# A change to a kernel

A Trainium2 kernel in Tile for eight cores. Each change is traced through the code before it is run; then its result is given, and at the end why.

## The inputs

From the reference program:

~~~python
kernel_name = 'mk_pixart_seq_d2_seqx_r4_8d52cf'
~~~

The reference program's inputs, by name, type and shape, before any split over the cores:

~~~text
x: bfloat16 [2, 1024, 256]
ctx_1024: bfloat16 [2, 154, 256]
cond_1024: bfloat16 [2, 256]
L0_xcond_Wq: bfloat16 [256, 256]
L0_xcond_bq: bfloat16 [256]
L0_xcond_Wkv: bfloat16 [256, 512]
L0_xcond_bkv: bfloat16 [512]
L0_xcond_Wp: bfloat16 [256, 256]
L0_xcond_bp: bfloat16 [256]
L0_xcond_Wss_q: bfloat16 [256, 512]
L0_xcond_bss_q: bfloat16 [512]
L0_xcond_Wss_kv: bfloat16 [256, 512]
L0_xcond_bss_kv: bfloat16 [512]
L1_xcond_ln_gamma: bfloat16 [256]
L1_xcond_ln_beta: bfloat16 [256]
L1_xcond_Wq: bfloat16 [256, 256]
L1_xcond_Wk: bfloat16 [256, 256]
L1_xcond_Wv: bfloat16 [256, 256]
L1_xcond_router_W: bfloat16 [768, 3]
L1_xcond_router_b: bfloat16 [3]
L1_xcond_e_w1: bfloat16 [3, 768, 512]
L1_xcond_e_b1: bfloat16 [3, 512]
L1_xcond_e_w2: bfloat16 [3, 512, 256]
L1_xcond_e_b2: bfloat16 [3, 256]
L1_xcond_gate_w1: bfloat16 [768, 256]
L1_xcond_gate_b1: bfloat16 [256]
L1_xcond_gate_w2: bfloat16 [256, 256]
L1_xcond_gate_b2: bfloat16 [256]
L1_xcond_out_w: bfloat16 [256, 256]
L1_xcond_out_b: bfloat16 [256]
~~~

## The kernel

This version passes the check below. Parts that the changes do not touch are left out, as marked.

~~~python
from contextlib import ExitStack
from concourse import bass, mybir
from concourse.libnrt import get_dma_mask_from_physical, ArmIdentity
from concourse.replica_groups import logical_to_physical_core_id
BF = mybir.dt.bfloat16
F32 = mybir.dt.float32
ACT = mybir.ActivationFunctionType
ALU = mybir.AluOpType
AX = mybir.AxisListType
EPS = 1e-5
NK, NR, HK = 154, 26, 77
def input_shard_spec():
    return {
        "x": ("core_a", ("core_b", "hbm"), None),
        "ctx_1024": ("core_a", None, None),
        "cond_1024": ("core_a", None),
    }
def kernel(tc, ins, outs):
    nc = tc.nc
    out = outs[0]
    x_d = ins["x"][0]
    ctx_d = ins["ctx_1024"][0]
    cond_d = ins["cond_1024"]
    I0 = {k[len("L0_xcond_"):]: v for k, v in ins.items() if k.startswith("L0_xcond_")}
    I1 = {k[len("L1_xcond_"):]: v for k, v in ins.items() if k.startswith("L1_xcond_")}
    with ExitStack() as es:
        cp = es.enter_context(tc.sbuf_pool(name="const", bufs=1))
        wk = es.enter_context(tc.sbuf_pool(name="work", bufs=2))
        pp = es.enter_context(tc.psum_pool(name="ps", bufs=3))
        def ct(shape, dt, name):
            return cp.tile(shape, dt, name=name)
        def pmm(shape, dt=F32):
            return pp.tile(shape, dt, name="mm", tag="mm", bufs=5)
        def psc():
            return pp.tile([128, 4, 128], F32, name="sc", tag="sc", bufs=3)
        V, A, P, T = nc.vector, nc.scalar, nc.gpsimd, nc.tensor
        def rows(v, n):
            return v.rearrange("(r c) -> r c", c=128)
        xt = ct([128, 2, 256], BF, "xt")
        ctx = ct([HK, 2, 256], BF, "ctx")
        rowsA = ct([10, 128], BF, "rowsA")
        rowsB = ct([20, 128], BF, "rowsB")
        brow = ct([128, 1920], BF, "brow")
        rW = ct([128, 6, 3], BF, "rW")
        WA = ct([128, 4096], BF, "WA")
        P.dma_start(out=rowsA[0:2, :], in_=rows(cond_d[0], 2))
        P.dma_start(out=rowsA[6:10, :], in_=rows(I0["bss_kv"], 4))
        nc.sync.dma_start(out=ctx[:], in_=ctx_d.rearrange("(p j) c -> p j c", j=2))
        nc.sync.dma_start(out=xt[:], in_=x_d.rearrange("(t p) c -> p t c", p=128))
        def wload(src, name, kt, n, at=None):
            t = ct([128, kt, n], BF, name) if at is None else WA[:, at:at + kt * n].rearrange("p (k n) -> p k n", k=kt)
            nc.sync.dma_start(out=t if at is not None else t[:], in_=src.rearrange("(k p) n -> p k n", p=128))
            return t
        def rload(t, r, v, n):
            nc.sync.dma_start(out=t[r:r + n, :], in_=rows(v, n))
        def brload(c, v, eng=None):
            (eng or nc.sync).dma_start(out=brow[0:1, c:c + v.shape[0]], in_=v.rearrange("(o n) -> o n", o=1))
        ident = ct([128, 128], BF, "ident")
# ... lines 59 to 61 left out
        ones = ct([128, 128], BF, "ones")
# ... lines 63 to 80 left out
        V.memset(ebase[:], 2.718281828459045)
        rload(rowsA, 2, I0["bss_q"], 4)
        Wsskv = wload(I0["Wss_kv"], "Wsskv", 2, 512, 0)
        Wkv = wload(I0["Wkv"], "Wkv", 2, 512, 2048)
        Wssq = wload(I0["Wss_q"], "Wssq", 2, 512, 1024)
        rload(rowsB, 0, I0["bq"], 2)
        Wq0 = wload(I0["Wq"], "Wq0", 2, 256, 3072)
        Wk1 = wload(I1["Wk"], "Wk1", 2, 256, 3584)
        brload(1664, I0["bkv"][256:512])
        Wq1 = wload(I1["Wq"], "Wq1", 2, 256)
        Wv1 = wload(I1["Wv"], "Wv1", 2, 256)
        Wp = wload(I0["Wp"], "Wp", 2, 256)
        Gw1 = wload(I1["gate_w1"], "Gw1", 6, 256)
        brload(1024, I0["bp"])
        rload(rowsB, 2, I1["ln_gamma"], 2)
        W1 = [wload(I1["e_w1"][0], "W1_0", 6, 512)]
        rload(rowsB, 4, I1["ln_beta"], 2)
        rload(rowsB, 6, I1["gate_b1"], 2)
        nc.sync.dma_start(out=rowsB[8:20, :], in_=I1["e_b1"].rearrange("e (r c) -> (e r) c", c=128))
        W1.append(wload(I1["e_w1"][1], "W1_1", 6, 512))
        nc.sync.dma_start(out=rW[:], in_=I1["router_W"].rearrange("(k p) n -> p k n", p=128))
        W1.append(wload(I1["e_w1"][2], "W1_2", 6, 512))
        Gw2 = wload(I1["gate_w2"], "Gw2", 2, 256)
        W2 = ct([128, 12, 256], BF, "W2")
        nc.sync.dma_start(out=W2[:], in_=I1["e_w2"].rearrange("e (k p) n -> p (e k) n", p=128))
        Wo = wload(I1["out_w"], "Wo", 2, 256)
        P.affine_select(out=ident[:], in_=ident[:], pattern=[[-1, 128]], compare_op=ALU.is_equal, fill=0.0, base=0, channel_multiplier=1)
        P.affine_select(out=mask8[:], in_=mask8[:], pattern=[[-16, 8]], compare_op=ALU.is_ge, fill=0.0, base=0, channel_multiplier=1)
        mhalf = ct([128, 2], F32, "mhalf")
        P.memset(mhalf[:], -0.5)
        P.affine_select(out=mask8[:], in_=mask8[:], pattern=[[16, 8]], compare_op=ALU.is_ge, fill=0.0, base=15, channel_multiplier=-1)
        P.affine_select(out=blk[:], in_=blk[:], pattern=[[-32, 4]], compare_op=ALU.is_ge, fill=0.0, base=0, channel_multiplier=1)
        P.affine_select(out=blk[:], in_=blk[:], pattern=[[32, 4]], compare_op=ALU.is_ge, fill=0.0, base=NR - 1, channel_multiplier=-1)
        xkvR = ct([128, 2, 4, 32], BF, "xkvR")
        P.memset(xkvR[:], 0.0)
        krem = ct([128, 2, 8, 32], BF, "krem")
        vrem = ct([128, 4, 4, 17], BF, "vrem")
        P.memset(krem[:], 0.0)
        fl = [None]
        def fill(n, w=256):
            if fl[0] is None:
                fl[0] = pp.tile([128, 512], F32, name="fl", tag="sc", bufs=3)
            for _ in range(n):
                T.matmul(fl[0][:, 0:w], lhsT=ones[:], rhs=zt[:, 0:w], start=True, stop=True)
        def ln_stat(src, i, mv, n):
            V.bn_stats(out=st9[:n, i, 0:6], in_=src)
            V.bn_aggr(out=mv, in_=st9[:n, i, :])
        def ln_apply(dst, src, mv, rs, i, n):
            V.tensor_scalar(out=dst, in0=src, scalar1=mv[:n, i, 0:1], scalar2=rs[:n, i:i + 1], op0=ALU.subtract, op1=ALU.mult)
        mask128 = ct([128, 8, 128], BF, "mask128")
        kT = ct([128, 2, NK], BF, "kT")
        km = ct([128, 2, 8, 128], BF, "km")
        def mk_mask(j):
            if j < 4:
                A.activation(mask128[:, j, :], ones[:], ACT.Copy, scale=mask8[:, j:j + 1])
            else:
                P.tensor_scalar(out=mask128[:, j, :], in0=ones[:], scalar1=mask8[:, j:j + 1], scalar2=1.0, op0=ALU.mult, op1=ALU.mult)
        def mk_km(hg):
            m, q = hg // 2, hg % 2
            V.tensor_tensor(out=km[:, m, q * 4:q * 4 + 4, :], in0=kT[:, m, 0:128].unsqueeze(1).to_broadcast([128, 4, 128]), in1=mask128[:, q * 4:q * 4 + 4, :], op=ALU.mult)
# ... lines 141 to 155 left out
        qT = ct([128, 2, 256], BF, "qT")
        def mod_mm(W):
            pss = pmm([128, 4])
            for m in range(4):
                for k in range(2):
                    T.matmul(pss[:, m:m + 1], lhsT=W[:, k, m * 128:(m + 1) * 128], rhs=su[:, k:k + 1], start=(k == 0), stop=(k == 1))
            return pss
        def mod_add(w, pss):
            V.scalar_tensor_tensor(out=ss[:, w, :], in0=pss[:], scalar=0.5, in1=colsA[:, 2 + w * 4:6 + w * 4], op0=ALU.mult, op1=ALU.add)
        def front():
# ... lines 166 to 217 left out
            pX = [pp.tile([128, 256], BF, name="pX", tag="sc", bufs=3) for _ in range(2)]
# ... lines 219 to 228 left out
            fill(1)
            pQ = [pmm([128, 256]) for _ in range(2)]
            for m in range(2):
                for k in range(2):
                    T.matmul(pQ[m][:], lhsT=Wq0[:, k, m * 128:(m + 1) * 128], rhs=xqT[:, k, :], start=(k == 0), stop=(k == 1))
            V.tensor_scalar(out=qT[:, 0, :], in0=pQ[0][:], scalar1=colsB[:, 0:1], scalar2=None, op0=ALU.add)
            A.activation(qT[:, 1, :], pQ[1][:], ACT.Identity, bias=colsB[:, 1:2])
            pV = pmm([128, 256])
            for k in range(2):
                T.matmul(pV[:], lhsT=xkvT[:, k, 0:128], rhs=Wkv[:, k, 256:512], start=(k == 0), stop=False)
            T.matmul(pV[:], lhsT=ones[:], rhs=brow[:, 1664:1920], start=False, stop=True)
            A.copy(vext[:, :, 0:16], pV[:].rearrange("p (h d) -> p h d", d=16))
            for m in range(2):
                P.tensor_tensor(out=krem[:, m, :, 0:NR], in0=kT[:, m, 128:NK].unsqueeze(1).to_broadcast([128, 8, NR]), in1=mask8[:].unsqueeze(2).to_broadcast([128, 8, NR]), op=ALU.mult)
            P.tensor_copy(vrem[:, :, :, 16], blk[:].unsqueeze(1).to_broadcast([128, 4, 4]))
            P.tensor_copy(anch[:], colsA[:, 0:2])
            brload(1536, I1["router_b"], P)
            brload(768, I1["gate_b2"], P)
            brload(0, I1["e_b2"].rearrange("e h -> (e h)"), P)
            brload(1280, I1["out_b"], P)
            fl[0] = None
        ops = []
        NOW = {"T": 16.5, "A": 17.0, "V": 16.45, "P": 18.7}
        class Bank:
            def __init__(self, shape, dt=F32, tag="mm"):
                self.shape, self.dt, self.tag, self.tile, self.left, self.end = shape, dt, tag, None, 0, 0.0
            def __getitem__(self, key):
                if self.tile is None:
                    self.tile = pp.tile(self.shape, self.dt, name="b" + self.tag, tag=self.tag, bufs=SLOTS[self.tag])
                return self.tile[key]
        SLOTS = {"sc": 3, "mm": 5}
        class Op:
            pass
        def op(eng, dur, fn, deps=(), banks=(), rel=0.0):
            o = Op()
            o.eng, o.dur, o.fn, o.deps, o.banks, o.rel, o.end, o.prio = eng, dur / 1000, fn, [d for d in deps if d], list(banks), rel, None, 0.0
            for b in o.banks:
                b.left += 1
            ops.append(o)
            return o
        def lat(a, b):
            if a.eng == b.eng:
                return 0.13 if a.eng in "VP" else (0.0 if a.eng == "T" else 0.08)
            return 0.17
        def schedule():
            for o in reversed(ops):
                o.prio += o.dur
                for d in o.deps:
                    d.prio = max(d.prio, o.prio + lat(d, o))
            free, used, todo, order = dict(NOW), {"sc": [], "mm": []}, list(ops), []
            live = {"sc": 0, "mm": 0}
            freed = {"sc": [0.0] * 3, "mm": [0.0] * 5}
            opened = set()
            while todo:
                best = {}
                for o in todo:
                    if any(d.end is None for d in o.deps):
                        continue
                    st = max([free[o.eng], o.rel] + [d.end + lat(d, o) for d in o.deps])
                    ok = True
                    for b in o.banks:
                        if b not in opened:
                            if not freed[b.tag]:
                                ok = False
                                break
                            st = max(st, min(freed[b.tag]) + 0.17)
                    if ok:
                        best.setdefault(o.eng, []).append((st, o))
                pick = None
                for eng, c in best.items():
                    st, o = min(c, key=lambda x: x[0])
                    for st2, o2 in sorted(c, key=lambda x: -x[1].prio):
                        if o2.prio > o.prio + 0.3 and st2 < st + 0.7 * o.dur or st2 <= st + 0.05 and o2.prio > o.prio:
                            st, o = st2, o2
                            break
                    if pick is None or st < pick[0]:
                        pick = (st, o)
                st, o = pick
                o.end = st + o.dur
                free[o.eng] = o.end
                for b in o.banks:
                    if b not in opened:
                        opened.add(b)
                        freed[b.tag].remove(min(freed[b.tag]))
                    b.left -= 1
                    b.end = max(b.end, o.end)
                    if b.left == 0:
                        freed[b.tag].append(b.end)
                todo.remove(o)
                order.append((st, len(order), o))
            for _, _, o in sorted(order, key=lambda x: x[:2]):
                o.fn()
        def mmv(out, l, r, start, stop):
            T.matmul(out, lhsT=l, rhs=r, start=start, stop=stop, skip_group_check=True)
        C = 0.52
        PT = ct([128, 2, 16, 128], BF, "PT")
        PR = ct([128, 2, 4, 128], BF, "PR")
        K1T = ct([128, 2, NK], BF, "K1T")
        WqT = ct([128, 2, 2, 128], BF, "WqT")
        G = ct([128, 2, NK], BF, "G")
        V1 = ct([HK, 2, 256], BF, "V1")
        hb = ct([128, 14], BF, "hb")
        hbF = ct([128, 14], F32, "hbF")
        nxT = ct([128, 2, 256], BF, "nxT")
        x1 = ct([128, 2, 256], F32, "x1")
        OT = ct([128, 2, 256], BF, "OT")
        evT = ct([128, 2, 256], BF, "evT")
        pr = ct([128, 2, 3], F32, "pr")
        hT = ct([128, 2, 14, 128], BF, "hT")
        g = ct([128, 2, 256], F32, "g")
        tg = ct([128, 2, 256], F32, "tg")
        mine = [ct([128, 256], BF, f"mine{t}") for t in range(2)]
        toks = [slice(0, 128), slice(128, 256)]
        pO = [Bank([128, 16, 17]) for _ in range(2)]
        kmo = [None] + [op("V", 335, lambda hg=hg: mk_km(hg)) for hg in range(1, 4)]
        bV2 = Bank([128, 256])
        def f_v2():
            for k in range(2):
                mmv(bV2[:], xkvR[:, k, :, :], Wkv[:, k, 256:512], k == 0, False)
            mmv(bV2[:], ones[:], brow[:, 1664:1920], False, True)
        def f_vrem():
            V.tensor_tensor(out=vrem[:, :, :, 0:16], in0=bV2[:].rearrange("p (g j d) -> p g j d", g=4, j=4), in1=blk[:].unsqueeze(1).unsqueeze(3).to_broadcast([128, 4, 4, 16]), op=ALU.mult)
        v2o = op("T", 400, f_v2, banks=[bV2])
        vrem_o = op("V", 335, f_vrem, [v2o], [bV2])
        pvs = [None, None]
        prev_s = prev_e = None
        for i in range(10):
            t, hg = i // 5, i % 5
            b = Bank([128, 4, 128], tag="sc")
            def f_s(b=b, t=t, hg=hg):
                for j in range(4):
                    if hg < 4:
                        mmv(b[:, j, :], km[:, hg // 2, (hg % 2) * 4 + j, :], qT[:, hg // 2, toks[t]], True, True)
                    else:
                        mmv(b[:, j, :], krem[:, j // 2, (j % 2) * 4:(j % 2) * 4 + 4, :], qT[:, j // 2, toks[t]], True, True)
            def f_e(b=b, t=t, hg=hg):
                A.activation(PT[:, t, hg * 4:hg * 4 + 4, :] if hg < 4 else PR[:, t], b[:], ACT.Exp, scale=0.25)
            def f_pv(t=t, hg=hg):
                for j in range(4):
                    if hg < 4:
                        h = hg * 4 + j
                        mmv(pO[t][:, h, :], PT[:, t, h, :], vext[:, h, :], h == 0, False)
                    else:
                        mmv(pO[t][:, j * 4:j * 4 + 4, :], PR[:, t, j, :], vrem[:, j], False, j == 3)
            so = op("T", 270, f_s, [prev_s, kmo[hg] if hg < 4 else None], [b])
            eo = op("A", 478, f_e, [so, prev_e], [b])
            pvs[t] = op("T", 75 if hg < 4 else 145, f_pv, [eo, pvs[t], vrem_o if hg == 4 else None], [pO[t]])
# ... lines 376 to 379 left out
        def f_k1():
            for m in range(2):
                for k in range(2):
                    mmv(bK1[:, m, :], Wk1[:, k, m * 128:(m + 1) * 128], ctxT[:, k, :], k == 0, k == 1)
        def f_w():
            for h in range(2):
                for f in range(2):
                    T.transpose(bW[:, h, f, :], Wq1[:, f, h * 128:(h + 1) * 128], ident[:])
        def f_g():
            for f in range(2):
                for h in range(2):
                    mmv(bG[:, f, :], WqT[:, h, f, :], K1T[:, h, :], h == 0, h == 1)
        def f_v1(j):
            for k in range(2):
                mmv(bV1[j][:HK], ctxT[:, k, j * HK:(j + 1) * HK], Wv1[:, k, :], k == 0, k == 1)
        o = op("T", 320, f_k1, banks=[bK1])
        k1o = op("V", 385, lambda: V.tensor_copy(K1T[:], bK1[:]), [o], [bK1])
        o = op("T", 266, f_w, banks=[bW])
        wqo = op("V", 331, lambda: V.tensor_copy(WqT[:], bW[:]), [o], [bW])
        o = op("T", 320, f_g, [k1o, wqo], [bG])
        go = op("V", 385, lambda: V.tensor_scalar(out=G[:], in0=bG[:], scalar1=1.0 / 16, scalar2=None, op0=ALU.mult), [o], [bG])
# ... lines 401 to 403 left out
            v1o.append(op("V", 331, lambda j=j: V.tensor_copy(V1[:, j, :], bV1[j][:HK]), [o], [bV1[j]]))
        o = op("T", 30, lambda: T.transpose(bB[:], rowsB[:], ident[0:20, 0:20]), banks=[bB], rel=20.6)
        cbo = op("V", 85, lambda: V.tensor_copy(colsB[:, 2:20], bB[:, 2:20]), [o], [bB])
        def w1(i, k):
            if i < 2:
                return Gw1[:, k, i * 128:(i + 1) * 128]
            return W1[(i - 2) // 4][:, k, ((i - 2) % 4) * 128:((i - 2) % 4 + 1) * 128]
        WREL = [19.6, 22.6, 24.0, 25.2]
        HREL = [22.6, 24.0, 25.2, 25.2]
        bA = Bank([128, 14])
        bH = Bank([14, 128], BF)
        def f_anch(r):
            for i in r:
                for k in range(2):
                    T.matmul(bA[:, i:i + 1], lhsT=w1(i, 4 + k), rhs=anch[:, k:k + 1], start=(k == 0), stop=(k == 1))
        o = None
        for q, r in enumerate((range(2), range(2, 6), range(6, 10), range(10, 14))):
            o = op("T", 52 * len(r), lambda r=r: f_anch(r), [o], [bA], rel=WREL[q])
        o = hbfo = op("V", 83, lambda: V.tensor_tensor(out=hbF[:], in0=bA[:], in1=colsB[:, 6:20], op=ALU.add), [o, cbo], [bA])
        o = op("P", 130, lambda: P.tensor_copy(hb[:], hbF[:]), [o])
        o = op("T", 70, lambda: T.transpose(bH[:], hb[:], ident[:]), [o], [bH])
        hbo = op("V", 131, lambda: V.tensor_copy(hbT[0:14, :], bH[:]), [o], [bH])
        nxo, evo, x1o, exps = [None] * 2, [None] * 2, [None] * 2, [None] * 2
        def post(t):
            tok = toks[t]
            rD = wk.tile([128, 16], F32, name="rD")
            O = wk.tile([128, 256], BF, name="O")
            mv = wk.tile([128, 1, 2], F32, name="mvn")
            rs = wk.tile([128, 1], F32, name="rsn")
            n1 = wk.tile([128, 256], BF, name="n1")
            nm = wk.tile([128, 1], F32, name="nm")
            P1 = wk.tile([128, NK], BF, name="P1")
            d1 = wk.tile([128, 1], F32, name="d1")
            P1T = wk.tile([HK, 2, 128], BF, name="P1T")
            px, bT = Bank([128, 256]), Bank([128, 2, 128], BF)
            bN = [Bank([128, 128], BF) for _ in range(2)]
            bS, bP = Bank([128, NK]), Bank([128, 2, 128], BF)
            bE = [Bank([128, 128]) for _ in range(2)]
            o = op("V", 165, lambda: V.reciprocal(rD[:], pO[t][:, :, 16]), [pvs[t]], [pO[t]])
            oo = op("V", 335, lambda: V.tensor_tensor(out=O[:].rearrange("p (h d) -> p h d", d=16), in0=pO[t][:, :, 0:16], in1=rD[:].unsqueeze(2).to_broadcast([128, 16, 16]), op=ALU.mult), [o], [pO[t]])
            def f_x():
                mmv(px[:], ident[:], xt[:, t, :], True, False)
                mmv(px[:], ones[:], brow[:, 1024:1280], False, False)
            xo = op("T", 266, f_x, [o], [px], rel=20.0)
            def f_t(src, dst):
                for m in range(2):
                    T.transpose(dst[:, m, :], src[:, m * 128:(m + 1) * 128], ident[:])
            o = op("T", 133, lambda: f_t(O, bT), [oo], [bT])
            o = op("V", 198, lambda: V.tensor_copy(OT[:, :, tok], bT[:]), [o], [bT])
            def f_wp():
                for k in range(2):
                    mmv(px[:], OT[:, k, tok], Wp[:, k, :], False, k == 1)
            o = op("T", 266, f_wp, [o, xo], [px])
            st = op("V", 331, lambda: V.bn_stats(out=st9[:, 4 + t, 0:6], in_=px[:]), [o], [px])
            ag = op("V", 78, lambda: V.bn_aggr(out=mv[:, 0, :], in_=st9[:, 4 + t, :]), [st])
            po = op("P", 505, lambda: P.tensor_tensor(out=rs[:], in0=mv[:, :, 1], in1=mhalf[:, 0:1], op=ALU.pow), [ag])
            x1o[t] = op("A", 264, lambda: A.copy(x1[:, t, :], px[:]), [st], [px])
            o = op("V", 323, lambda: ln_apply(n1[:], x1[:, t, :], mv, rs, 0, 128), [po, x1o[t]])
            n0 = op("T", 66, lambda: T.transpose(bN[0][:], n1[:, 0:128], ident[:]), [o], [bN[0]])
            n1o = op("T", 66, lambda: T.transpose(bN[1][:], n1[:, 128:256], ident[:]), [o], [bN[1]])
            a = op("V", 252, lambda: V.tensor_scalar(out=nxT[:, 0, tok], in0=bN[0][:], scalar1=colsB[:, 2:3], scalar2=colsB[:, 4:5], op0=ALU.mult, op1=ALU.add), [n0, cbo], [bN[0]])
            b = op("A", 344, lambda: A.activation(nxT[:, 1, tok], bN[1][:], ACT.Identity, scale=colsB[:, 3:4], bias=colsB[:, 5:6]), [n1o, cbo], [bN[1]])
            nxo[t] = [a, b]
            def f_s():
                for k in range(2):
                    mmv(bS[:], nxT[:, k, tok], G[:, k, :], k == 0, k == 1)
            o = op("T", 160, f_s, [a, b, go], [bS])
            o = op("V", 225, lambda: V.tensor_reduce(out=nm[:], in_=bS[:], axis=AX.X, op=ALU.max, negate=True), [o], [bS])
            exps[t] = o = op("A", 366, lambda: A.activation(P1[:], bS[:], ACT.Exp, bias=nm[:], accum_out=d1[:]), [o], [bS])
            o = op("V", 75, lambda: V.reciprocal(d1[:], d1[:]), [o])
            o = op("V", 169, lambda: V.tensor_scalar(out=P1[:], in0=P1[:], scalar1=d1[:], scalar2=None, op0=ALU.mult), [o])
            def f_p():
                for j in range(2):
                    T.transpose(bP[:HK, j, :], P1[:, j * HK:(j + 1) * HK], ident[:])
            o = op("T", 133, f_p, [o], [bP])
            po = op("V", 198, lambda: V.tensor_copy(P1T[:], bP[:HK]), [o], [bP])
            def f_ev(m):
                for j in range(2):
                    mmv(bE[m][:], V1[:, j, m * 128:(m + 1) * 128], P1T[:, j, :], j == 0, j == 1)
            e0 = op("T", 133, lambda: f_ev(0), [po] + v1o, [bE[0]])
            e1 = op("T", 133, lambda: f_ev(1), [po] + v1o, [bE[1]])
            evo[t] = [op("V", 198, lambda: V.tensor_copy(evT[:, 0, tok], bE[0][:]), [e0], [bE[0]]),
                      op("A", 158, lambda: A.copy(evT[:, 1, tok], bE[1][:]), [e1], [bE[1]])]
        post(0)
        post(1)
        swo = op("A", 1283, lambda: None, [exps[0], exps[1]])
        def comb(k, tok):
            return nxT[:, k, tok] if k < 2 else evT[:, k - 2, tok]
        pro = [None, None]
        def router(t):
            tok = toks[t]
            bR = Bank([128, 3])
            nm = wk.tile([128, 1], F32, name="nmr")
            z = wk.tile([128, 3], F32, name="zr")
            ez = wk.tile([128, 3], F32, name="ez")
            d = wk.tile([128, 1], F32, name="dr")
            def f_r():
                T.matmul(bR[:], lhsT=ones[:], rhs=brow[:, 1536:1539], start=True, stop=False)
                for k in range(2):
                    T.matmul(bR[:], lhsT=anch[:, k:k + 1].to_broadcast([128, 128]), rhs=rW[:, 4 + k, :], start=False, stop=False)
                for k in range(4):
                    T.matmul(bR[:], lhsT=comb(k, tok), rhs=rW[:, k, :], start=False, stop=(k == 3))
            o = op("T", 180, f_r, evo[t] + nxo[t], [bR], rel=25.5)
            o = op("V", 68, lambda: V.tensor_reduce(out=nm[:], in_=bR[:], axis=AX.X, op=ALU.max), [o], [bR])
            o = op("V", 128, lambda: V.tensor_scalar(out=z[:], in0=bR[:], scalar1=nm[:], scalar2=None, op0=ALU.subtract), [o], [bR])
            o = op("P", 824, lambda: P.tensor_tensor(out=ez[:], in0=ebase[:], in1=z[:], op=ALU.pow), [o])
            o = op("V", 72, lambda: V.tensor_reduce(out=d[:], in_=ez[:], axis=AX.X, op=ALU.add), [o])
            o = op("V", 75, lambda: V.reciprocal(d[:], d[:]), [o])
            pro[t] = op("V", 131, lambda: V.tensor_scalar(out=pr[:, t, :], in0=ez[:], scalar1=d[:], scalar2=None, op0=ALU.mult), [o])
        hto = {}
        ACTB = {(0, 1), (0, 2), (1, 1), (1, 0), (1, 2)}
        prev_o = prev_c = prev_a = None
        for t in range(2):
            router(t)
            for b in range(4):
                n = 4 if b < 3 else 2
                bh = Bank([128, 4, 128], tag="sc")
                def f_o(bh=bh, t=t, b=b, n=n):
                    for j in range(n):
                        for k in range(2):
                            mmv(bh[:, j, :], w1(b * 4 + j, k), comb(k, toks[t]), j == 0 and k == 0, False)
                byact = (t, b) in ACTB
                def f_c(bh=bh, t=t, b=b, n=n, byact=byact):
                    if not byact:
                        mmv(bh[:, 0:n, :], hbT[:], ident[:, b * 4:b * 4 + n].unsqueeze(2).to_broadcast([128, n, 128]), False, False)
                    for j in range(n):
                        for k in range(2, 4):
                            mmv(bh[:, j, :], w1(b * 4 + j, k), comb(k, toks[t]), False, j == n - 1 and k == 3)
                def f_a(bh=bh, t=t, b=b, n=n, byact=byact):
                    if byact:
                        for j in range(n):
                            A.activation(hT[:, t, b * 4 + j, :], bh[:, j, :], ACT.Silu, bias=hbF[:, b * 4 + j:b * 4 + j + 1])
                        return
                    A.activation(hT[:, t, b * 4:b * 4 + n, :], bh[:, 0:n, :], ACT.Silu)
                prev_o = op("T", n * 133, f_o, nxo[t] + [prev_o], [bh], rel=HREL[b])
                prev_c = op("T", n * (133 if byact else 200), f_c, evo[t] + [prev_o, prev_c, None if byact else hbo], [bh], rel=HREL[b])
                prev_a = hto[t, b] = op("A", n * 251 if byact else (478 if n == 4 else 264), f_a, [prev_c, prev_a, swo, hbfo if byact else None], [bh])
        def second(t):
            bg, bt, bo = Bank([128, 256]), Bank([128, 2, 128], BF), Bank([128, 256])
            def f_g():
                mmv(bg[:], ones[:], brow[:, 768:1024], True, False)
                for k in range(2):
                    mmv(bg[:], hT[:, t, k, :], Gw2[:, k, :], False, k == 1)
            o = op("T", 400, f_g, [hto[t, 0]], [bg], rel=27.5)
            o = op("A", 264, lambda: A.activation(tg[:, t, :], bg[:], ACT.Tanh, scale=0.5), [o], [bg])
            gob = op("P", 363, lambda: P.tensor_scalar(out=g[:, t, :], in0=tg[:, t, :], scalar1=0.5, scalar2=0.5, op0=ALU.mult, op1=ALU.add), [o])
            acc = [wk.tile([128, 256], F32 if e < 2 else BF, name=f"acc{e}") for e in range(3)]
            prev = None
            for e in range(3):
                be = Bank([128, 256])
                def f_e(be=be, e=e, ks=range(4)):
                    for k in ks:
                        if k == 0:
                            mmv(be[:], ones[:], brow[:, e * 256:(e + 1) * 256], True, False)
                        mmv(be[:], hT[:, t, 2 + 4 * e + k, :], W2[:, 4 * e + k, :], False, k == 3)
                def f_acc(be=be, e=e):
                    if e == 0:
                        V.tensor_scalar(out=acc[e][:], in0=be[:], scalar1=pr[:, t, 0:1], scalar2=None, op0=ALU.mult)
                    else:
                        V.scalar_tensor_tensor(out=acc[e][:], in0=be[:], scalar=pr[:, t, e:e + 1], in1=acc[e - 1][:], op0=ALU.mult, op1=ALU.add)
                o = op("T", 400, lambda f=f_e: f(ks=range(2)), [hto[t, e]], [be], rel=30.0)
                o = op("T", 266, lambda f=f_e: f(ks=range(2, 4)), [hto[t, e + 1], o], [be])
                prev = op("V", 396, f_acc, [o, prev, pro[t]], [be])
            def f_t():
                for m in range(2):
                    T.transpose(bt[:, m, :], acc[2][:, m * 128:(m + 1) * 128], ident[:])
            o = op("T", 133, f_t, [prev], [bt])
            rT = wk.tile([128, 2, 128], BF, name="rT")
            r = op("V", 198, lambda: V.tensor_copy(rT[:], bt[:]), [o], [bt])
            b0 = op("T", 133, lambda: mmv(bo[:], ones[:], brow[:, 1280:1536], True, False), [prev], [bo])
            def f_po():
                for k in range(2):
                    mmv(bo[:], rT[:, k, :], Wo[:, k, :], False, k == 1)
            o = op("T", 266, f_po, [r, b0], [bo], rel=30.6)
            y = wk.tile([128, 256], F32, name="y")
            o = op("V", 335, lambda: V.tensor_tensor(out=y[:], in0=bo[:], in1=g[:, t, :], op=ALU.mult), [o, gob], [bo])
            o = op("V", 335, lambda: V.tensor_tensor(out=mine[t][:], in0=y[:], in1=x1[:, t, :], op=ALU.add), [o, x1o[t]])
            o.prio = 2.5 if t == 0 else 0.0
        second(0)
        second(1)
        E = mybir.EngineType
        with tc.manual_schedule(engines={E.PE, E.Activation, E.DVE, E.Pool}):
            front()
            schedule()
        every = [WA[:, t * 2048:t * 2048 + 2048].rearrange("p (r c) -> p r c", r=8) for t in range(2)]
        with tc.collective(replica_groups=[list(range(8))], shared_outs=every, sems=2) as cc:
            for arm in tc.SwitchCoreId([mybir.EngineType.Pool], n=256):
                base = arm.logical - arm.logical % 8
                rank = arm.logical % 8
                phys = lambda r: logical_to_physical_core_id(base + r, arm.node_id_4)
                if rank:
                    dst = ArmIdentity(phys(0), n=128).pa
                    for t in range(2):
                        cc.remote_dma(every[t][:, rank, :], mine[t][:], remote_sem=cc.sems[t], pid=dst.pnc, routing_id=dst.rid, dma_engine_mask=get_dma_mask_from_physical(int(arm) % 128, phys(0)))
                else:
                    cc.wait_entry_barrier(synchronizes=every)
# ... lines 600 to 607 left out
~~~

## The check

Each version is built for the chip and then run in the instruction-level simulator with its race detector on. The run must end, and the outputs must be finite and agree with the reference within bounds. A version can fail by a data race, a semaphore race, a deadlock, NaN or inf, wrong values, a read of memory that it has not written, or a refusal by the build. The simulator fills memory that was never written with NaN and refuses most reads of bytes that still belong to an earlier tile. Tile gives a tile its slot at its first write; tiles of one tag take their slots in the order in which the code first writes them, while other ready work may be reordered; a deadlock over slots is found when the kernel is built.

## Change 1, to the kernel above

~~~diff
--- before.py
+++ after.py
@@ -1,3 +1,4 @@
+import random
 from contextlib import ExitStack
 from concourse import bass, mybir
 from concourse.libnrt import get_dma_mask_from_physical, ArmIdentity
@@ -8,6 +9,8 @@
 ALU = mybir.AluOpType
 AX = mybir.AxisListType
 EPS = 1e-5
+PLAN = (0, 0.0, 0.3)
+FLAG = lambda v: v > 0
 NK, NR, HK = 154, 26, 77
 def input_shard_spec():
     return {
@@ -40,7 +43,10 @@
         ctx = ct([HK, 2, 256], BF, "ctx")
         rowsA = ct([10, 128], BF, "rowsA")
         rowsB = ct([20, 128], BF, "rowsB")
-        brow = ct([128, 1920], BF, "brow")
+        brow = ct([128, 768], BF, "brow")
+        eb2 = ct([128, 768], BF, "eb2")
+        gb2 = ct([128, 256], BF, "gb2")
+        ob = ct([128, 256], BF, "ob")
         rW = ct([128, 6, 3], BF, "rW")
         WA = ct([128, 4096], BF, "WA")
         P.dma_start(out=rowsA[0:2, :], in_=rows(cond_d[0], 2))
@@ -86,12 +92,12 @@
         rload(rowsB, 0, I0["bq"], 2)
         Wq0 = wload(I0["Wq"], "Wq0", 2, 256, 3072)
         Wk1 = wload(I1["Wk"], "Wk1", 2, 256, 3584)
-        brload(1664, I0["bkv"][256:512])
+        brload(512, I0["bkv"][256:512])
         Wq1 = wload(I1["Wq"], "Wq1", 2, 256)
         Wv1 = wload(I1["Wv"], "Wv1", 2, 256)
         Wp = wload(I0["Wp"], "Wp", 2, 256)
         Gw1 = wload(I1["gate_w1"], "Gw1", 6, 256)
-        brload(1024, I0["bp"])
+        brload(0, I0["bp"])
         rload(rowsB, 2, I1["ln_gamma"], 2)
         W1 = [wload(I1["e_w1"][0], "W1_0", 6, 512)]
         rload(rowsB, 4, I1["ln_beta"], 2)
@@ -101,9 +107,13 @@
         nc.sync.dma_start(out=rW[:], in_=I1["router_W"].rearrange("(k p) n -> p k n", p=128))
         W1.append(wload(I1["e_w1"][2], "W1_2", 6, 512))
         Gw2 = wload(I1["gate_w2"], "Gw2", 2, 256)
+        bc = lambda v, n: v.rearrange("(o n) -> o n", o=1).to_broadcast([128, n])
+        nc.sync.dma_start(out=gb2[:], in_=bc(I1["gate_b2"], 256))
         W2 = ct([128, 12, 256], BF, "W2")
         nc.sync.dma_start(out=W2[:], in_=I1["e_w2"].rearrange("e (k p) n -> p (e k) n", p=128))
+        nc.sync.dma_start(out=eb2[:], in_=bc(I1["e_b2"].rearrange("e h -> (e h)"), 768))
         Wo = wload(I1["out_w"], "Wo", 2, 256)
+        nc.sync.dma_start(out=ob[:], in_=bc(I1["out_b"], 256))
         P.affine_select(out=ident[:], in_=ident[:], pattern=[[-1, 128]], compare_op=ALU.is_equal, fill=0.0, base=0, channel_multiplier=1)
         P.affine_select(out=mask8[:], in_=mask8[:], pattern=[[-16, 8]], compare_op=ALU.is_ge, fill=0.0, base=0, channel_multiplier=1)
         mhalf = ct([128, 2], F32, "mhalf")
@@ -236,18 +246,15 @@
             pV = pmm([128, 256])
             for k in range(2):
                 T.matmul(pV[:], lhsT=xkvT[:, k, 0:128], rhs=Wkv[:, k, 256:512], start=(k == 0), stop=False)
-            T.matmul(pV[:], lhsT=ones[:], rhs=brow[:, 1664:1920], start=False, stop=True)
+            T.matmul(pV[:], lhsT=ones[:], rhs=brow[:, 512:768], start=False, stop=True)
             A.copy(vext[:, :, 0:16], pV[:].rearrange("p (h d) -> p h d", d=16))
             for m in range(2):
                 P.tensor_tensor(out=krem[:, m, :, 0:NR], in0=kT[:, m, 128:NK].unsqueeze(1).to_broadcast([128, 8, NR]), in1=mask8[:].unsqueeze(2).to_broadcast([128, 8, NR]), op=ALU.mult)
             P.tensor_copy(vrem[:, :, :, 16], blk[:].unsqueeze(1).to_broadcast([128, 4, 4]))
             P.tensor_copy(anch[:], colsA[:, 0:2])
-            brload(1536, I1["router_b"], P)
-            brload(768, I1["gate_b2"], P)
-            brload(0, I1["e_b2"].rearrange("e h -> (e h)"), P)
-            brload(1280, I1["out_b"], P)
+            brload(256, I1["router_b"], P)
             fl[0] = None
-        ops = []
+        ops, sinks = [], []
         NOW = {"T": 16.5, "A": 17.0, "V": 16.45, "P": 18.7}
         class Bank:
             def __init__(self, shape, dt=F32, tag="mm"):
@@ -268,41 +275,56 @@
             return o
         def lat(a, b):
             if a.eng == b.eng:
-                return 0.13 if a.eng in "VP" else (0.0 if a.eng == "T" else 0.08)
-            return 0.17
-        def schedule():
+                return {"V": 0.128, "P": 0.128, "T": 0.0, "A": 0.1}[a.eng]
+            return 0.2 if a.eng == "T" else 0.18 if b.eng == "T" else 0.145
+        def plan(seed, noise, look):
+            rng = random.Random(seed)
+            for o in ops:
+                o.pr, o.end, o.p2 = o.prio, None, 0.0
             for o in reversed(ops):
-                o.prio += o.dur
+                o.pr += o.dur
                 for d in o.deps:
-                    d.prio = max(d.prio, o.prio + lat(d, o))
-            free, used, todo, order = dict(NOW), {"sc": [], "mm": []}, list(ops), []
-            live = {"sc": 0, "mm": 0}
+                    d.pr = max(d.pr, o.pr + lat(d, o))
+            for o in ops:
+                o.pr += noise * rng.gauss(0, 1)
+            left, bend = {}, {}
+            for o in ops:
+                for b in o.banks:
+                    left[b] = left.get(b, 0) + 1
+            free, todo, order = dict(NOW), list(ops), []
             freed = {"sc": [0.0] * 3, "mm": [0.0] * 5}
             opened = set()
             while todo:
                 best = {}
                 for o in todo:
-                    if any(d.end is None for d in o.deps):
+                    st = max(free[o.eng], o.rel)
+                    for d in o.deps:
+                        if d.end is None:
+                            st = None
+                            break
+                        st = max(st, d.end + lat(d, o))
+                    if st is None:
                         continue
-                    st = max([free[o.eng], o.rel] + [d.end + lat(d, o) for d in o.deps])
                     ok = True
                     for b in o.banks:
                         if b not in opened:
                             if not freed[b.tag]:
                                 ok = False
                                 break
-                            st = max(st, min(freed[b.tag]) + 0.17)
+                            st = max(st, min(freed[b.tag]) + 0.2)
                     if ok:
                         best.setdefault(o.eng, []).append((st, o))
                 pick = None
                 for eng, c in best.items():
                     st, o = min(c, key=lambda x: x[0])
-                    for st2, o2 in sorted(c, key=lambda x: -x[1].prio):
-                        if o2.prio > o.prio + 0.3 and st2 < st + 0.7 * o.dur or st2 <= st + 0.05 and o2.prio > o.prio:
+                    for st2, o2 in sorted(c, key=lambda x: -x[1].pr):
+                        if o2.pr > o.pr + 0.3 and st2 < st + look * o.dur or st2 <= st + 0.05 and o2.pr > o.pr:
                             st, o = st2, o2
                             break
                     if pick is None or st < pick[0]:
                         pick = (st, o)
+                if pick is None:
+                    return None
                 st, o = pick
                 o.end = st + o.dur
                 free[o.eng] = o.end
@@ -310,19 +332,25 @@
                     if b not in opened:
                         opened.add(b)
                         freed[b.tag].remove(min(freed[b.tag]))
-                    b.left -= 1
-                    b.end = max(b.end, o.end)
-                    if b.left == 0:
-                        freed[b.tag].append(b.end)
+                    left[b] -= 1
+                    bend[b] = max(bend.get(b, 0.0), o.end)
+                    if left[b] == 0:
+                        freed[b.tag].append(bend[b])
                 todo.remove(o)
                 order.append((st, len(order), o))
-            for _, _, o in sorted(order, key=lambda x: x[:2]):
+            order.sort(key=lambda x: x[:2])
+            return order, [o.end for o in sinks]
+        def schedule():
+            for _, _, o in plan(*PLAN)[0]:
                 o.fn()
         def mmv(out, l, r, start, stop):
             T.matmul(out, lhsT=l, rhs=r, start=start, stop=stop, skip_group_check=True)
         C = 0.52
         PT = ct([128, 2, 16, 128], BF, "PT")
         PR = ct([128, 2, 4, 128], BF, "PR")
+        okf = ct([128, 2, 32], BF, "okf")
+        bad = ct([1, 1], mybir.dt.int32, "bad")
+        cnt = ct([1, 1], F32, "cnt")
         K1T = ct([128, 2, NK], BF, "K1T")
         WqT = ct([128, 2, 2, 128], BF, "WqT")
         G = ct([128, 2, NK], BF, "G")
@@ -345,22 +373,28 @@
         def f_v2():
             for k in range(2):
                 mmv(bV2[:], xkvR[:, k, :, :], Wkv[:, k, 256:512], k == 0, False)
-            mmv(bV2[:], ones[:], brow[:, 1664:1920], False, True)
+            mmv(bV2[:], ones[:], brow[:, 512:768], False, True)
         def f_vrem():
             V.tensor_tensor(out=vrem[:, :, :, 0:16], in0=bV2[:].rearrange("p (g j d) -> p g j d", g=4, j=4), in1=blk[:].unsqueeze(1).unsqueeze(3).to_broadcast([128, 4, 4, 16]), op=ALU.mult)
         v2o = op("T", 400, f_v2, banks=[bV2])
         vrem_o = op("V", 335, f_vrem, [v2o], [bV2])
+        safe = [None]
         pvs = [None, None]
         prev_s = prev_e = None
         for i in range(10):
             t, hg = i // 5, i % 5
             b = Bank([128, 4, 128], tag="sc")
             def f_s(b=b, t=t, hg=hg):
+                last = safe[0] is None
                 for j in range(4):
                     if hg < 4:
-                        mmv(b[:, j, :], km[:, hg // 2, (hg % 2) * 4 + j, :], qT[:, hg // 2, toks[t]], True, True)
+                        mmv(b[:, j, :], km[:, hg // 2, (hg % 2) * 4 + j, :], qT[:, hg // 2, toks[t]], True, last)
+                        row = ident[:, hg * 4 + j:hg * 4 + j + 1].to_broadcast([128, 128])
                     else:
-                        mmv(b[:, j, :], krem[:, j // 2, (j % 2) * 4:(j % 2) * 4 + 4, :], qT[:, j // 2, toks[t]], True, True)
+                        mmv(b[:, j, :], krem[:, j // 2, (j % 2) * 4:(j % 2) * 4 + 4, :], qT[:, j // 2, toks[t]], True, last)
+                        row = ident[:, j * 4:j * 4 + 4].unsqueeze(2).to_broadcast([128, 4, 32])
+                    if not last:
+                        mmv(b[:, j, :], row, safe[0][:, t, :], False, True)
             def f_e(b=b, t=t, hg=hg):
                 A.activation(PT[:, t, hg * 4:hg * 4 + 4, :] if hg < 4 else PR[:, t], b[:], ACT.Exp, scale=0.25)
             def f_pv(t=t, hg=hg):
@@ -424,6 +458,7 @@
         o = op("T", 70, lambda: T.transpose(bH[:], hb[:], ident[:]), [o], [bH])
         hbo = op("V", 131, lambda: V.tensor_copy(hbT[0:14, :], bH[:]), [o], [bH])
         nxo, evo, x1o, exps = [None] * 2, [None] * 2, [None] * 2, [None] * 2
+        oks = []
         def post(t):
             tok = toks[t]
             rD = wk.tile([128, 16], F32, name="rD")
@@ -440,10 +475,12 @@
             bS, bP = Bank([128, NK]), Bank([128, 2, 128], BF)
             bE = [Bank([128, 128]) for _ in range(2)]
             o = op("V", 165, lambda: V.reciprocal(rD[:], pO[t][:, :, 16]), [pvs[t]], [pO[t]])
+            oks.append(op("P", 130, lambda: P.tensor_scalar(out=okf[:, t, 0:16], in0=rD[:], scalar1=1e-30, scalar2=None, op0=ALU.is_ge), [o]))
+            oks.append(op("P", 130, lambda: P.tensor_scalar(out=okf[:, t, 16:32], in0=rD[:], scalar1=1e30, scalar2=None, op0=ALU.is_le), [o]))
             oo = op("V", 335, lambda: V.tensor_tensor(out=O[:].rearrange("p (h d) -> p h d", d=16), in0=pO[t][:, :, 0:16], in1=rD[:].unsqueeze(2).to_broadcast([128, 16, 16]), op=ALU.mult), [o], [pO[t]])
             def f_x():
                 mmv(px[:], ident[:], xt[:, t, :], True, False)
-                mmv(px[:], ones[:], brow[:, 1024:1280], False, False)
+                mmv(px[:], ones[:], brow[:, 0:256], False, False)
             xo = op("T", 266, f_x, [o], [px], rel=20.0)
             def f_t(src, dst):
                 for m in range(2):
@@ -486,6 +523,11 @@
                       op("A", 158, lambda: A.copy(evT[:, 1, tok], bE[1][:]), [e1], [bE[1]])]
         post(0)
         post(1)
+        bF = Bank([1, 64])
+        o = op("T", 60, lambda: mmv(bF[:], ones[:, 0:1], okf[:].rearrange("p a b -> p (a b)"), True, True), oks, [bF])
+        o = op("V", 130, lambda: V.tensor_reduce(out=cnt[:], in_=bF[:], axis=AX.X, op=ALU.add), [o], [bF])
+        o = op("V", 70, lambda: V.tensor_scalar(out=bad[:], in0=cnt[:], scalar1=8191.5, scalar2=None, op0=ALU.is_lt), [o])
+        o.prio = 9.0
         swo = op("A", 1283, lambda: None, [exps[0], exps[1]])
         def comb(k, tok):
             return nxT[:, k, tok] if k < 2 else evT[:, k - 2, tok]
@@ -498,7 +540,7 @@
             ez = wk.tile([128, 3], F32, name="ez")
             d = wk.tile([128, 1], F32, name="dr")
             def f_r():
-                T.matmul(bR[:], lhsT=ones[:], rhs=brow[:, 1536:1539], start=True, stop=False)
+                T.matmul(bR[:], lhsT=ones[:], rhs=brow[:, 256:259], start=True, stop=False)
                 for k in range(2):
                     T.matmul(bR[:], lhsT=anch[:, k:k + 1].to_broadcast([128, 128]), rhs=rW[:, 4 + k, :], start=False, stop=False)
                 for k in range(4):
@@ -538,30 +580,39 @@
                 prev_o = op("T", n * 133, f_o, nxo[t] + [prev_o], [bh], rel=HREL[b])
                 prev_c = op("T", n * (133 if byact else 200), f_c, evo[t] + [prev_o, prev_c, None if byact else hbo], [bh], rel=HREL[b])
                 prev_a = hto[t, b] = op("A", n * 251 if byact else (478 if n == 4 else 264), f_a, [prev_c, prev_a, swo, hbfo if byact else None], [bh])
+        zg = ct([128, 2, 256], F32, "zg")
+        xg = ct([128, 2, 256], F32, "xg")
         def second(t):
             bg, bt, bo = Bank([128, 256]), Bank([128, 2, 128], BF), Bank([128, 256])
             def f_g():
-                mmv(bg[:], ones[:], brow[:, 768:1024], True, False)
-                for k in range(2):
-                    mmv(bg[:], hT[:, t, k, :], Gw2[:, k, :], False, k == 1)
-            o = op("T", 400, f_g, [hto[t, 0]], [bg], rel=27.5)
-            o = op("A", 264, lambda: A.activation(tg[:, t, :], bg[:], ACT.Tanh, scale=0.5), [o], [bg])
+                for k in range(2):
+                    mmv(bg[:], hT[:, t, k, :], Gw2[:, k, :], k == 0, k == 1)
+            o = op("T", 266, f_g, [hto[t, 0]], [bg], rel=27.5)
+            o = op("V", 335, lambda: V.tensor_tensor(out=zg[:, t, :], in0=bg[:], in1=gb2[:], op=ALU.add), [o], [bg])
+            o = op("A", 306, lambda: A.activation(tg[:, t, :], zg[:, t, :], ACT.Tanh, scale=0.5), [o])
             gob = op("P", 363, lambda: P.tensor_scalar(out=g[:, t, :], in0=tg[:, t, :], scalar1=0.5, scalar2=0.5, op0=ALU.mult, op1=ALU.add), [o])
+            og = wk.tile([128, 256], F32, name="og")
+            o = op("P", 600, lambda: P.tensor_tensor(out=og[:], in0=g[:, t, :], in1=ob[:], op=ALU.mult), [gob], rel=31.0)
+            xgo = op("P", 600, lambda: P.tensor_tensor(out=xg[:, t, :], in0=og[:], in1=x1[:, t, :], op=ALU.add), [o, x1o[t]])
+            bm = [wk.tile([128, 256], F32, name=f"bm{e}") for e in range(3)]
+            o = None
+            for e in range(3):
+                def f_bm(e=e):
+                    if e == 0:
+                        P.tensor_scalar(out=bm[0][:], in0=eb2[:, 0:256], scalar1=pr[:, t, 0:1], scalar2=1.0, op0=ALU.mult, op1=ALU.mult)
+                    else:
+                        P.scalar_tensor_tensor(out=bm[e][:], in0=eb2[:, e * 256:(e + 1) * 256], scalar=pr[:, t, e:e + 1], in1=bm[e - 1][:], op0=ALU.mult, op1=ALU.add)
+                o = op("P", 363 if e == 0 else 600, f_bm, [o, pro[t]], rel=29.5)
             acc = [wk.tile([128, 256], F32 if e < 2 else BF, name=f"acc{e}") for e in range(3)]
-            prev = None
+            prev = o
             for e in range(3):
                 be = Bank([128, 256])
                 def f_e(be=be, e=e, ks=range(4)):
                     for k in ks:
-                        if k == 0:
-                            mmv(be[:], ones[:], brow[:, e * 256:(e + 1) * 256], True, False)
-                        mmv(be[:], hT[:, t, 2 + 4 * e + k, :], W2[:, 4 * e + k, :], False, k == 3)
+                        mmv(be[:], hT[:, t, 2 + 4 * e + k, :], W2[:, 4 * e + k, :], k == 0, k == 3)
                 def f_acc(be=be, e=e):
-                    if e == 0:
-                        V.tensor_scalar(out=acc[e][:], in0=be[:], scalar1=pr[:, t, 0:1], scalar2=None, op0=ALU.mult)
-                    else:
-                        V.scalar_tensor_tensor(out=acc[e][:], in0=be[:], scalar=pr[:, t, e:e + 1], in1=acc[e - 1][:], op0=ALU.mult, op1=ALU.add)
-                o = op("T", 400, lambda f=f_e: f(ks=range(2)), [hto[t, e]], [be], rel=30.0)
+                    V.scalar_tensor_tensor(out=acc[e][:], in0=be[:], scalar=pr[:, t, e:e + 1], in1=(acc[e - 1] if e else bm[2])[:], op0=ALU.mult, op1=ALU.add)
+                o = op("T", 266, lambda f=f_e: f(ks=range(2)), [hto[t, e]], [be], rel=28.5)
                 o = op("T", 266, lambda f=f_e: f(ks=range(2, 4)), [hto[t, e + 1], o], [be])
                 prev = op("V", 396, f_acc, [o, prev, pro[t]], [be])
             def f_t():
@@ -570,21 +621,44 @@
             o = op("T", 133, f_t, [prev], [bt])
             rT = wk.tile([128, 2, 128], BF, name="rT")
             r = op("V", 198, lambda: V.tensor_copy(rT[:], bt[:]), [o], [bt])
-            b0 = op("T", 133, lambda: mmv(bo[:], ones[:], brow[:, 1280:1536], True, False), [prev], [bo])
             def f_po():
                 for k in range(2):
-                    mmv(bo[:], rT[:, k, :], Wo[:, k, :], False, k == 1)
-            o = op("T", 266, f_po, [r, b0], [bo], rel=30.6)
+                    mmv(bo[:], rT[:, k, :], Wo[:, k, :], k == 0, k == 1)
+            o = op("T", 266, f_po, [r], [bo], rel=30.6)
             y = wk.tile([128, 256], F32, name="y")
             o = op("V", 335, lambda: V.tensor_tensor(out=y[:], in0=bo[:], in1=g[:, t, :], op=ALU.mult), [o, gob], [bo])
-            o = op("V", 335, lambda: V.tensor_tensor(out=mine[t][:], in0=y[:], in1=x1[:, t, :], op=ALU.add), [o, x1o[t]])
+            def f_y():
+                eng, dst = (P, mine[t]) if safe[0] is not None else (V, mine[t])
+                eng.tensor_tensor(out=dst[:], in0=y[:], in1=xg[:, t, :], op=ALU.add)
+            o = op("V", 335, f_y, [o, xgo])
             o.prio = 2.5 if t == 0 else 0.0
+            sinks.append(o)
         second(0)
         second(1)
         E = mybir.EngineType
         with tc.manual_schedule(engines={E.PE, E.Activation, E.DVE, E.Pool}):
             front()
             schedule()
+            flag = nc.values_load(bad[0:1, 0:1], engines=(E.PE, E.Activation, E.DVE, E.Pool), min_val=0, max_val=1)
+        with tc.If(FLAG(flag), preferred_fallthrough_block=False):
+            nmx = ct([128, 2, 16], BF, "nmx")
+            nmT = ct([128, 2, 128], BF, "nmT")
+            V.memset(nmT[:], 0.0)
+            for t in range(2):
+                for h in range(16):
+                    bM = pmm([128, NK])
+                    mmv(bM[:, 0:128], qT[:, h // 8, toks[t]], km[:, h // 8, h % 8, :], True, True)
+                    mmv(bM[:, 128:NK], qT[:, h // 8, toks[t]], krem[:, h // 8, h % 8, 0:NR], True, True)
+                    V.tensor_reduce(out=nmx[:, t, h:h + 1], in_=bM[:], axis=AX.X, op=ALU.max, negate=True)
+                bT = pmm([16, 128], BF)
+                T.transpose(bT[:], nmx[:, t, :], ident[:])
+                V.tensor_copy(nmT[0:16, t, :], bT[:])
+            safe[0] = nmT
+            for o in ops:
+                for b in o.banks:
+                    b.tile = None
+            for o in ops:
+                o.fn()
         every = [WA[:, t * 2048:t * 2048 + 2048].rearrange("p (r c) -> p r c", r=8) for t in range(2)]
         with tc.collective(replica_groups=[list(range(8))], shared_outs=every, sems=2) as cc:
             for arm in tc.SwitchCoreId([mybir.EngineType.Pool], n=256):
~~~

### Trace

1. The hunks, in order.
- Header: `random`, `PLAN`, `FLAG`.
- `brow` goes from 1920 to 768 columns. New are `eb2` [128,768], `gb2` and `ob` [128,256].
- `bkv` moves to columns 512:768, `bp` to 0:256, `router_b` to 256:259. Three broadcast loads run on sync, and three Pool row loads go.
- `plan` replaces the body of `schedule`, with new latencies.
- New consts `okf`, `bad`, `cnt`. `f_s` gains an optional second matmul.
- `post` gains two Pool compares each. Bank `bF` (tag mm) and a count follow.
- `second` moves biases from PE to V and Pool: `zg`, `xg`, `og`, `bm0..2`.
- `values_load` plus a `tc.If` that replays every op with a subtracted maximum.

2. `brow` indices. Writers: 0:256 `bp`, 256:259 `router_b`, 512:768 `bkv`, all in row 0. Readers: `f_x` 0:256, `f_r` 256:259, `pV` and `f_v2` 512:768. They agree and do not overlap. The matmuls use all 128 rows, so rows 1..127 must be zero. Their fill is in left-out lines that the change does not edit. No printed reader uses an old column above 768. The part of `front` left out cannot be checked for one.

3. Broadcast loads. `bc` views a DRAM vector as [1,n] and repeats it to [128,n]. The source repeats and the destination names each element once. The Trainium skill's DMA page allows a source to repeat. For `eb2`, n = 3·256 = 768. All three tiles are written in full on all partitions, so V and Pool read no unwritten row.

4. Is the algebra of `second` unchanged?
- Gate: the old bank held bias + h·Gw2. Now `zg = bg + gb2`, then Tanh with scale 0.5. Equal.
- Experts: `bm[0] = eb2[0:256]*pr0`, `bm[1]` adds `pr1`, `bm[2]` adds `pr2`. Then `acc[0] = be*pr0 + bm[2]`, and `acc[1]`, `acc[2]` chain. The sum is Σ pr_e(be_e + b_e). Equal.
- Output: old (bo + out_b)·g + x1, new bo·g + (g·ob + x1). Equal.

5. Do starts replace the removed bias matmuls? `be`: ks 0,1 give `k == 0` start at the first, and ks 2,3 give no start and stop at 3. `bg` and `bo` start at k=0. Each has its own bank, so no other start clears its bits in between. Hidden units for the first half of expert e are 2+4e and 3+4e: for e=0 block 0, for e=2 units 10, 11 in block 2, matching `hto[t, e]`. The second half, 12 and 13, is block 3, matching `hto[t, e + 1]`.

6. Engines and memories. Pool's new compute operands are `rD`, `okf`, `g`, `ob`, `og`, `x1`, `xg`, `eb2`, `pr`, `bm` and, in the replay, `y` and `mine[t]`, all SBUF. `bg`, `bo`, `be` and `bF` are read by V only. No V instruction takes two PSUM inputs. `P.scalar_tensor_tensor` is new on Pool; the Trainium skill does not say whether Pool has that instruction. `P.tensor_scalar` with `scalar2=None` and a compare is another new form. Neither breaks a stated memory rule, so both stay as a small build risk.

7. The detector. `okf` is [128,2,32]. Each `post` writes 0:16 and 16:32, so 64 columns are all written before `bF`, whose deps are all four `oks`. `ones[:, 0:1]` gives [1,64], matching the bank. The count is 128·64 = 8192 when every reciprocal lies in 1e-30..1e30. The test is `8192 < 8191.5`, so `bad` = 0. bf16 holds 0 and 1 exactly, PSUM adds in fp32, and `cnt` is fp32. With ordinary scores the denominator sums about 154 exponentials and lies far inside the bounds, so the branch is not taken.

8. Could `plan` order a slot badly or return None? An op is eligible only when every dep has an `end`, and starts at or after it plus latency. A bank opens only after a slot is in `freed`, at its time plus 0.2. After sorting by start, the last user of the freed bank started before that time, so it is still written before the new bank's first writer. `left` is counted from all ops, including `bF`. If all five mm slots were held by banks whose remaining ops needed another bank, None would be subscripted. The two `pO` banks can be held together, and per `post` the overlap is `px` with `bT`, or two `bN`, or two `bE`. Two tokens interleaved could hold pO[1], px, bT and a few short banks such as `bK1` or `bA`. Of these short banks `bK1` finishes without opening another, and `bA` needs only `cbo` through `bB`, itself short. A full jam would need several half-open chains at once, and the earliest-start choice makes it unlikely. It is not provable by hand.

9. Missing deps. `xgo` depends on `og` and `x1o[t]`, and `f_y` on `y` and `xgo`. `f_acc` for e=0 gets `prev = o`, the last `bm`. The Tanh reads `zg` through its dep. So no reader is written in code before its writer, and Tile adds the waits. wk tags `og`, `bm0..2` have two tiles each for `bufs=2`, so none recycles.

10. The If body must build. Per head, `bM` takes 154 fp32 columns, 616 bytes, inside one bank. Its second start clears bits over the finished first part, but no data. `nmx` is bf16, from a max reduce; this is a selection, not a sum, though a builder check might still object. The transpose takes [128,16] to [16,128] bf16, matching `pmm([16, 128], BF)`. `nmT` is zeroed first, then rows 0:16 are copied. For hg=2, j=1, the row picks ident column 9, and `km[:, 1, 1]` is head 9. For the remainder, j=3 picks 12..15 as [128,4,32], and `krem[:, 1, 4:8]` matches.

11. Does the replay deadlock over slots? It runs in definition order, after `b.tile = None`. bV2 opens and closes. pO[0] and pO[1] stay open, and each K1/W/G/V1/B/A/H bank opens and closes in turn, with the few left-out bank definitions (lines 376 to 379, 401 to 403) not visible. In `post(0)` the live ones are pO[1], px, bT: 3. Then pO[1] with two bN or two bE: 3. In `second` it is one. The sc banks each close with their own exp or Silu, so three suffice. The peak is below 5, and every release precedes the next need in program order.

12. Late binding. The If rebinds kernel-level `t`, `h`, `b`, `o`, `bT`. `post`, `router` and `second` take `t` as parameter, and `post`, the only one of them that uses `bT`, has its own. `f_s`, `f_e`, `f_pv`, `f_o`, `f_c`, `f_a` carry defaults. No replayed closure sees a rebound name.

13. The flag. `values_load` names PE, Activation, DVE and Pool, and every instruction of the body is on those. `bad` is int32 [1,1], written by V before. Replay also writes `bad`, after the loads of it, a tracked write after read on SBUF. `mine[t]` is written by V or, in replay, Pool, before the collective reads it. WA is still read in replay (`Wkv`, `Wk1`), ahead of `wait_entry_barrier(synchronizes=every)`.

14. Space: const grows about 5 KiB and wk 8 KiB, on a kernel whose visible tiles sum well below 208 KiB. PSUM stays 5 + 3 = 8 banks.

15. Weighing. No printed line gives a certain fault. The remaining risks are all of the build: Pool's `scalar_tensor_tensor`, the bf16 max reduce, the flag's If. The riskiest new access is the single-count test feeding the branch, closed by 8192 against `scalar1=8191.5` with all 64 columns of `okf` written. The forecast is a pass, with a build refusal as the main alternative.

Verdict before the run: it passes the check (chance of passing: 75 in 100).

### Result

The version was refused by the build.

~~~text
ValueError: I-770: Engine Pool is invalid for TensorScalarPtr instruction. Must be DVE. A scalar_tensor_tensor runs only on the Vector engine (DVE), and the compiler refuses the program. Use nc.vector.scalar_tensor_tensor
~~~

## Trying a fix

Step 6 named this build risk: `P.scalar_tensor_tensor` in `f_bm`, new in change 1, is the TensorScalarPtr that I-770 refuses on Pool. The `e` = 1 and 2 instructions move to V, and so does their engine in `op`. `bm[0]`, a `P.tensor_scalar` as in `mk_mask`, stays.

~~~diff
--- before.py
+++ after.py
@@ -602,6 +602,6 @@
                         P.tensor_scalar(out=bm[0][:], in0=eb2[:, 0:256], scalar1=pr[:, t, 0:1], scalar2=1.0, op0=ALU.mult, op1=ALU.mult)
                     else:
-                        P.scalar_tensor_tensor(out=bm[e][:], in0=eb2[:, e * 256:(e + 1) * 256], scalar=pr[:, t, e:e + 1], in1=bm[e - 1][:], op0=ALU.mult, op1=ALU.add)
-                o = op("P", 363 if e == 0 else 600, f_bm, [o, pro[t]], rel=29.5)
+                        V.scalar_tensor_tensor(out=bm[e][:], in0=eb2[:, e * 256:(e + 1) * 256], scalar=pr[:, t, e:e + 1], in1=bm[e - 1][:], op0=ALU.mult, op1=ALU.add)
+                o = op("P" if e == 0 else "V", 363 if e == 0 else 335, f_bm, [o, pro[t]], rel=29.5)
             acc = [wk.tile([128, 256], F32 if e < 2 else BF, name=f"acc{e}") for e in range(3)]
             prev = o
~~~

No `scalar_tensor_tensor` is left on Pool, and the V form takes SBUF operands starting at partition 0, as `f_acc` already mixes types. No tile is added. Four ops change engine in `plan`, so its order shifts, but it stays topological and they hold no bank. The remaining risk is a second fault hidden behind the refusal, chiefly in the flag's If and its replay, which outweighs the risk of the patch. Chance of passing: 77 in 100.

The patched version was refused by the build.

~~~text
AssertionError: matmul: the stationary operand (lhsT) lowers to [[128, 128], [1, 4], [0, 32]], which must be a [K, M] pattern with exactly one free dimension (got 3 dims including the partition dim); slice or rearrange lhsT so its free dims merge (the compiler back end: "RHS AP can only have one free dimension")
~~~

### A second try, on top of the first

The first try's cause was right: I-770 is gone, and a second fault of change 1, which it hid, now shows. In the replay `safe[0]` is `nmT`, so `f_s` adds a matmul with `row` as `lhsT`. For `hg` = 4 `row` is `ident[:, j * 4:j * 4 + 4]` repeated to [128, 4, 32]: the message's [1, 4] and [0, 32], which cannot merge, so three dims with [128, 128]. For `hg` < 4 the one repeated column is one free dim; the `hbT` matmul repeats likewise, but as `rhs`. The repair needs the 128 columns in memory: `selR` holds each of 16 identity columns 32 times. `f_s` builds `row` in the first pass too, before it tests `last`, so the tile is made beside `safe` and written in the If.

~~~diff
--- before.py
+++ after.py
@@ -380,4 +380,5 @@
         vrem_o = op("V", 335, f_vrem, [v2o], [bV2])
         safe = [None]
+        selR = ct([128, 16, 32], BF, "selR")
         pvs = [None, None]
         prev_s = prev_e = None
@@ -393,5 +394,5 @@
                     else:
                         mmv(b[:, j, :], krem[:, j // 2, (j % 2) * 4:(j % 2) * 4 + 4, :], qT[:, j // 2, toks[t]], True, last)
-                        row = ident[:, j * 4:j * 4 + 4].unsqueeze(2).to_broadcast([128, 4, 32])
+                        row = selR[:, j * 4:j * 4 + 4, :]
                     if not last:
                         mmv(b[:, j, :], row, safe[0][:, t, :], False, True)
@@ -644,4 +645,5 @@
             nmx = ct([128, 2, 16], BF, "nmx")
             nmT = ct([128, 2, 128], BF, "nmT")
+            V.tensor_copy(selR[:], ident[:, 0:16].unsqueeze(2).to_broadcast([128, 16, 32]))
             V.memset(nmT[:], 0.0)
             for t in range(2):
~~~

Four adjacent rows of 32 in `selR` are 128 contiguous elements, one free dim, with head 4j + c at output partitions 32c to 32c + 31, as before. The first pass only slices the tile, as `wload` slices `WA` before its load; the replay reads it after the write. It costs 1 KiB per partition and no bank. The rest of the replay and its slot order are still unproved, which is the main risk. Chance of passing: 80 in 100.

The patched version passed the check.

The check accepts both edits together; no chip ran them. They cure the two build refusals. Two of the three expert-bias steps per token tile leave Pool for Vector, which gives up part of the change's move. The run does not show that the replay was executed. There `selR` also covers columns NR to 31 of each group, where `krem` is zero: a very negative maximum can make `Exp` overflow, and infinity times the zeros of `vrem` is NaN. That place still needs mending.

## Why change 1 failed

Two rules of the build decide the case, both from its messages. A `scalar_tensor_tensor` is accepted on the Vector engine only, wherever its operands lie. Outside the DoubleRow modes, a matmul's stationary operand must come down to one free dimension. One repeated column does, as `anch` in `f_r` shows; four columns, each repeated 32 times by a step of 0, do not, and the second try lays them out in memory.

Before the change, the printed calls of `scalar_tensor_tensor`, in `mod_add` and in `f_acc`, went through `V`, and `f_s` took only `km` and `krem` as `lhsT`, whose free dimensions merge. The second refusal stood in the replay inside the If: its body is built whether or not the flag would take it.

On a chip. The build refuses this version, so no program exists and nothing reaches a chip.

The trace in hindsight. Step 6 reached the exact line and misjudged it: it closed the instruction as "a small build risk", and step 15 left a build refusal as the main alternative. That the operands lie in SBUF says nothing about whether the engine accepts the instruction. The earlier kernel's printed uses of this name go through `V`, while its printed Pool arithmetic uses `tensor_scalar` and `tensor_tensor`. That could not prove the rule, but it called for a lower chance than 75.

Step 10 accepted the remainder row as [128,4,32] after matching head indices alone. It asked neither whether a stationary operand may keep two free dimensions, which the second refusal answers, nor what the row does to columns NR to 31 of each group. `krem` is zero there, so the added term leaves minus the maximum. The patched version keeps that, and no run shows what it does when the branch is taken. So two sentences of step 15 are false: printed lines did give a certain fault, a refusal by the build, and the remaining risks were not all of the build.

To carry over. When a change moves arithmetic to another engine, check each instruction name against that engine as well as its operands: `scalar_tensor_tensor` builds only on Vector, while `tensor_scalar` and `tensor_tensor` are accepted on Pool here. Check too that each `lhsT`, outside the DoubleRow modes, merges into one free dimension, also in a branch that the inputs are not expected to take.
